# A change to a kernel

A Trainium2 kernel in raw Bass. Each change is traced through the code before it is run; then its result is given, and at the end why.

## The inputs

From the reference program:

~~~python
kernel_name = 'mk_gps_d4_gnn_r16_3df359'
~~~

The reference program's inputs, by name, type and shape:

~~~text
x: float32 [512, 768]
src: int32 [16384]
dst: int32 [16384]
L0_gnn_W1: float32 [768, 6144]
L0_gnn_a_src1: float32 [8, 768]
L0_gnn_a_dst1: float32 [8, 768]
L0_gnn_b1: float32 [6144]
L0_gnn_W2: float32 [6144, 768]
L0_gnn_a_src2: float32 [1, 768]
L0_gnn_a_dst2: float32 [1, 768]
L0_gnn_b2: float32 [768]
L0_mix_ln1_g: float32 [768]
L0_mix_ln1_b: float32 [768]
L0_mix_qkv_w: float32 [768, 2304]
L0_mix_qkv_b: float32 [2304]
L0_mix_w_orf: float32 [12, 64, 384]
L0_mix_proj_w: float32 [768, 768]
L0_mix_proj_b: float32 [768]
L0_mix_ln2_g: float32 [768]
L0_mix_ln2_b: float32 [768]
L0_mix_fc1_w: float32 [768, 3072]
L0_mix_fc1_b: float32 [3072]
L0_mix_fc2_w: float32 [3072, 768]
L0_mix_fc2_b: float32 [768]
L0_ffn_input_ids: int32 [1, 128]
L0_ffn_gate_w: float32 [768, 8]
L0_ffn_gate_bias: float32 [8]
L0_ffn_w1: float32 [8, 768, 192]
L0_ffn_w2: float32 [8, 192, 768]
L0_ffn_w3: float32 [8, 768, 192]
L0_ffn_w1s: float32 [768, 192]
L0_ffn_w2s: float32 [192, 768]
L0_ffn_w3s: float32 [768, 192]
L1_gnn_W1: float32 [768, 768]
L1_gnn_a_src1: float32 [8, 96]
L1_gnn_a_dst1: float32 [8, 96]
L1_gnn_b1: float32 [768]
L1_gnn_W2: float32 [768, 768]
L1_gnn_a_src2: float32 [1, 768]
L1_gnn_a_dst2: float32 [1, 768]
L1_gnn_b2: float32 [768]
L1_mix_ln_gamma: float32 [768]
L1_mix_ln_beta: float32 [768]
L1_mix_w_qkv: float32 [2304, 768]
L1_mix_w_proj: float32 [768, 768]
L1_mix_b_proj: float32 [768]
L1_ffn_fc1_w: float32 [192, 768]
L1_ffn_fc1_b: float32 [192]
L1_ffn_fc2_w: float32 [768, 192]
L1_ffn_fc2_b: float32 [768]
L1_ffn_gate_pair: float32 [6, 2, 768]
L1_ffn_atom_in_w: float32 [5, 192, 768]
L1_ffn_atom_in_b: float32 [5, 192]
L1_ffn_atom_out_w: float32 [5, 768, 192]
L1_ffn_atom_out_b: float32 [5, 768]
L1_ffn_balance_bias: float32 [6, 2]
L2_gnn_W: float32 [768, 768]
L2_gnn_b: float32 [768]
L2_mix_Wq: float32 [768, 768]
L2_mix_bq: float32 [768]
L2_mix_Wk: float32 [768, 768]
L2_mix_bk: float32 [768]
L2_mix_Wv: float32 [768, 768]
L2_mix_bv: float32 [768]
L2_mix_Wo: float32 [768, 768]
L2_mix_bo: float32 [768]
L2_ffn_shared_gate: float32 [768, 1536]
L2_ffn_shared_up: float32 [768, 1536]
L2_ffn_shared_down: float32 [1536, 768]
L2_ffn_routed_gate: float32 [3, 768, 1536]
L2_ffn_routed_up: float32 [3, 768, 1536]
L2_ffn_routed_down: float32 [3, 1536, 768]
L2_ffn_router_w: float32 [768, 3]
L2_ffn_routing_bias: float32 [3]
L3_gnn_W: float32 [768, 768]
L3_gnn_b: float32 [768]
L3_mix_qkv_w: float32 [768, 2304]
L3_mix_qkv_b: float32 [2304]
L3_mix_proj_w: float32 [768, 768]
L3_mix_proj_b: float32 [768]
L3_mix_fc1_w: float32 [768, 3072]
L3_mix_fc1_b: float32 [3072]
L3_mix_fc2_w: float32 [3072, 768]
L3_mix_fc2_b: float32 [768]
L3_mix_ln1_w: float32 [768]
L3_mix_ln1_b: float32 [768]
L3_mix_ln2_w: float32 [768]
L3_mix_ln2_b: float32 [768]
L3_ffn_router_w: float32 [768, 8]
L3_ffn_w1: float32 [8, 768, 192]
L3_ffn_b1: float32 [8, 192]
L3_ffn_w2: float32 [8, 192, 768]
L3_ffn_b2: float32 [8, 768]
~~~

## The kernel

This version passes the check below. Parts that the changes do not touch are left out, as marked.

~~~python
from contextlib import ExitStack, contextmanager
import concourse.bass as bass
import numpy as np
from concourse import mybir
F32 = mybir.dt.float32
F32R = mybir.dt.float32r
BF16 = mybir.dt.bfloat16
I32 = mybir.dt.int32
I16 = mybir.dt.int16
ALU = mybir.AluOpType
ACT = mybir.ActivationFunctionType
AX_X = mybir.AxisListType.X
P = 128
N = 512
D = 768
KC = D // P
NT = N // P
# ... lines 18 to 25 left out
NCLS = 6
# ... lines 27 to 53 left out
    def due(self, sem, k=1):
        n = self.seen[sem.name] = self.seen.get(sem.name, 0) + k
        return n if self.i is None else self.i * self.per.get(sem.name, 0) + n
# ... lines 57 to 59 left out
    def step(self, ins):
        ins.then_inc(self.own, 1)
        self.eng.wait_ge(self.own, self.due(self.own))
# ... lines 63 to 66 left out
        before, held = dict(self.seen), dict(self.pending)
# ... lines 68 to 83 left out
    "experts0/act": {"dve_to_act": 6, "tile_for_act": 6, "bank_free_by_act0": 1, "bank_free_by_act1": 1,
        "bank_free_by_act2": 1, "bank_free_by_act3": 1, "bank_free_by_act4": 1, "bank_free_by_act5": 1},
    "experts0/dve": {"tile_for_dve": 18, "bank_free_by_dve0": 2, "bank_free_by_dve1": 2, "bank_free_by_dve2": 2,
        "bank_free_by_dve3": 2, "bank_free_by_dve4": 2, "bank_free_by_dve5": 2, "act_to_dve": 6,
        "bank_free_by_dve6": 6},
# ... lines 89 to 94 left out
    "attention1/act": {"dve_to_act": 6, "tile_for_act": 2, "bank_free_by_act3": 1, "bank_free_by_act0": 1},
# ... lines 96 to 113 left out
    "attention2/act": {"dve_to_act": 6, "tile_for_act": 2, "bank_free_by_act3": 1, "bank_free_by_act0": 1},
    "experts2/act": {"dve_to_act": 6, "tile_for_act": 6, "bank_free_by_act3": 1, "bank_free_by_act4": 1,
        "bank_free_by_act5": 1, "bank_free_by_act0": 1, "bank_free_by_act1": 1, "bank_free_by_act2": 1},
    "attention3/act": {"dve_to_act": 6, "tile_for_act": 2, "bank_free_by_act3": 1, "bank_free_by_act0": 1},
# ... lines 118 to 121 left out
    "experts2/dve": {"tile_for_dve": 13, "bank_free_by_dve0": 2, "bank_free_by_dve1": 2, "bank_free_by_dve2": 2,
        "bank_free_by_dve3": 2, "bank_free_by_dve4": 2, "bank_free_by_dve5": 2, "act_to_dve": 6,
        "bank_free_by_dve6": 1},
# ... lines 125 to 127 left out
    "mlp3/dve": {"tile_for_dve": 6, "bank_free_by_dve0": 1, "bank_free_by_dve1": 1, "bank_free_by_dve2": 1,
        "bank_free_by_dve3": 1, "bank_free_by_dve4": 1, "bank_free_by_dve5": 1, "act_to_dve": 6},
}
def build(nc, t, out, only=None, LOOP_EVENTS={}):
# ... lines 132 to 140 left out
    with ctx:
# ... lines 142 to 150 left out
        scr = sb("scr", [P, KC, N])
        aux = sb("aux", [P, 4, N])
        with ExitStack() as s:
            A, B, H = ((sb(f"{n}_hi", [P, KC, N], F32R, s), sb(f"{n}_lo", [P, KC, N], F32R, s)) for n in "ABH")
        exp_02, head_f, exp_1 = ((sb(f"{n}_0", [P, KC, N]), sb(f"{n}_1", [P, KC, N])) for n in ("exp_02", "head_f", "exp_1"))
        with ExitStack() as s:
            x_n = sb("x_n", [P, NT, D], F32R, s)
        w1_ring = sb("w1_ring", [P, 4, D])
# ... lines 159 to 162 left out
        row = sb("row", [P, N])
# ... lines 164 to 169 left out
        counts = sb("counts", [P, NT, N], I16)
        no_edge = sb("no_edge", [P, NT, N], BF16)
        junk = sb("junk", [1, 16])
        ident = sb("ident", [P, P])
        ones = sb("ones", [P, P])
        ones_r = sb("ones_r", [P, P], F32R)
        ones_b = sb("ones_b", [P, 2], BF16)
        nv = sb("nv", [P, 16, NT])
        al = sb("al", [P, 2, NT, GAT])
        with ExitStack() as s:
            e_hi = sb("e_hi", [P, NT, N], F32R, s)
            e_lo = sb("e_lo", [P, NT, N], F32R, s)
# ... lines 182 to 198 left out
        with ExitStack() as s:
            k_n = sb("k_n", [P, 2, NT, P], F32, s)
            v_n = sb("v_n", [P, 2, NT, P + 2], F32, s)
            q_t = sb("q_t", [P, 2, N], F32, s)
# ... lines 203 to 205 left out
        with ExitStack() as s:
            gate_s = sb("gate_s", [P, 12, NT, 8], F32, s)
            comb_n = sb("comb_n", [P, NT, 16], F32, s)
            with ExitStack() as s2:
                comb_t = sb("comb_t", [16, N], F32, s2)
# ... lines 211 to 214 left out
                atom_b = sb("atom_b", [ATOMS, D], F32, s2)
                route = sb("route", [ATOMS, 12], F32, s2)
                cls_w = sb("cls_w", [ATOMS, 8], F32, s2)
                rt = sb("rt", [P, 6, 32], F32, s2)
# ... lines 219 to 224 stand in the diff
        def w1_slot(n):
            return w1_ring[:, n] if n < 4 else w1_last[:, :]
        W1_RING, W1_EARLY = 5, 7
        def w1_blocks_at(slot):
            n = W1_EARLY + slot + sum(1 for u in range(slot) if u % 7 == 6)
            return [m for m in ((n, n + 1) if slot % 7 == 6 else (n,)) if m < GAT * KC]
        def v_at(group, m):
            u = 4 * group + m
            v = w1_ring[:, :, :].rearrange("p a d -> p (a d)")[:, u * 396:u * 396 + 396] if u < 7 else scr[:, 2, 0:396]
# ... lines 234 to 244 left out
        raw_used = sem("raw_used")
        tile_for = {"act": sem("tile_for_act"), "dve": sem("tile_for_dve")}
        bank_free = {r: [sem(f"bank_free_by_{r}{b}") for b in range(8)] for r in ("act", "dve")}
        act_to_dve, act_to_pe = sem("act_to_dve"), sem("act_to_pe")
        dve_to_act, dve_to_pe = sem("dve_to_act"), sem("dve_to_pe")
# ... lines 250 to 278 left out
        def _(pool):
            pool.memset(ident[:, :], 0.0).then_inc(pool_done, 1)
# ... lines 281 to 283 left out
            pool.iota(iota[:, :], pattern=[[1, N]], base=0, channel_multiplier=0).then_inc(setup_done, 1)
            pool.memset(ones[:, :], 1.0).then_inc(setup_done, 1)
            pool.memset(ones_r[:, :].bitcast(F32), 1.0).then_inc(setup_done, 1)
            pool.memset(ones_b[:, :], 1.0).then_inc(setup_done, 1)
            pool.memset(nv[:, :, :], 0.0).then_inc(setup_done, 1)
# ... lines 289 to 304 left out
        def _(pe):
            S = Side(pe, "pe", None, LOOP_EVENTS)
            S.pending = {}
            def use(b):
                if S.pending.get(b):
                    reader = S.pending.pop(b)
                    pe.wait_ge(bank_free[reader][b], S.due(bank_free[reader][b]))
            def done(mm, b, reader):
                mm.then_inc(tile_for[reader], 1)
                S.pending[b] = reader
# ... lines 315 to 317 left out
            def blocks_used(n=1, last=True):
# ... lines 319 to 321 left out
                pe.matmul(ps[0:2, 7, 0:2], ones_b[:, :], ones_b[:, :], start=True, stop=True,
                          skip_group_check=True).then_inc(w_used, n)
            def whole_block(turn, b):
                pe.wait_ge(raw_in[b], turn * 16 + 16)
            def whole_block_used():
                pe.matmul(ps[0:2, 7, 0:2], ones_b[:, :], ones_b[:, :], start=True, stop=True,
                          skip_group_check=True).then_inc(raw_used, 1)
# ... lines 329 to 337 left out
            def tile_t(b, g, j, X, reader, chunks=range(KC), c0=0, c1=N, since=None):
                use(b)
                for n, k in enumerate(chunks):
                    if since:
                        pe.wait_ge(dve_to_pe, since[k])
# ... lines 343 to 347 left out
            def turn_t(X, reader, since=None, last=True, staged=False, after=None):
                if since:
                    blocks(3)
                    if staged:
                        pe.wait_ge(dve_to_pe, since[2])
                    for j in range(3):
                        use(j)
                    for k in range(KC):
                        pe.wait_ge(dve_to_pe, since[k])
# ... lines 357 to 370 left out
            def turn_n(X, reader, mid=None, since=None, last=True):
                if since:
                    blocks(3)
                    for m in range(NT):
                        use(m)
                    for k in range(KC):
                        pe.wait_ge(dve_to_pe, since[k])
                        for m in range(NT):
                            c = slice(m * P, m * P + P)
                            mm = mm3(ps[:, m, 0:384].rearrange("p (j c) -> p j c", j=3), X[0][:, k, c], X[1][:, k, c],
                                     w_hi[:, 0, :, k], w_lo[:, 0, :, k], k == 0, k == KC - 1)
                            if k == KC - 1:
                                done(mm, m, reader)
                    if mid:
                        mid(0, NT - 1)
                    blocks_used(3, False)
                for g in range(1 if since else 0, 2):
                    blocks(3)
                    for m in range(NT):
                        b = (4 * g + m) % 6
                        use(b)
                        o = ps[:, b, 0:384].rearrange("p (j c) -> p j c", j=3)
                        c = slice(m * P, m * P + P)
                        for k in range(KC):
                            mm3_ = mm3(o, X[0][:, k, c], X[1][:, k, c], w_hi[:, g, :, k], w_lo[:, g, :, k],
                                       k == 0, k == KC - 1)
                        done(mm3_, b, reader)
# ... lines 398 to 406 stand in the diff
                                 e_hi[:, m], e_lo[:, m], m == 0, m == NT - 1)
                    done(mm, j, reader)
            def norm(since=None):
                use(6)
                for j in range(KC):
                    if since:
                        pe.wait_ge(dve_to_pe, since[j])
                    elif j in S.pending:
                        pe.wait_ge(bank_free["dve"][j], S.seen.get(bank_free["dve"][j].name, 0) + 1)
                    mm = pe.matmul(ps[:, 6], ones[:, :], norm_src[0][:, j], start=j == 0, stop=j == KC - 1,
                                   skip_group_check=True)
                done(mm, 6, "dve")
                use(7)
                for j in range(KC):
                    pe.wait_ge(act_to_pe, S.due(act_to_pe))
                    mm = pe.matmul(ps[:, 7], ones[:, :], aux[:, j % 4], start=j == 0, stop=j == KC - 1,
                                   skip_group_check=True)
# ... lines 424 to 426 left out
                normed[:] = chunks_due()
# ... lines 428 to 450 left out
            norm_src, normed = [x], [0] * KC
# ... lines 452 to 461 left out
            def gat_den():
                use(6)
                for m in range(NT):
                    pe.wait_ge(dve_to_pe, S.due(dve_to_pe))
                    pe.matmul(ps[:, 6], ones_r[:, :], e_hi[:, m], start=m == 0, stop=False, skip_group_check=True)
                    mm = pe.matmul(ps[:, 6], ones_r[:, :], e_lo[:, m], start=False, stop=m == NT - 1,
                                   skip_group_check=True)
# ... lines 469 to 494 left out
            def head_den():
                use(7)
                for m in range(NT):
                    pe.wait_ge(e_split, S.due(e_split))
                    pe.matmul(ps[:, 7], ones_r[:, :], e_hi[:, m], start=m == 0, stop=False, skip_group_check=True)
                    mm = pe.matmul(ps[:, 7], ones_r[:, :], e_lo[:, m], start=False, stop=m == NT - 1,
                                   skip_group_check=True)
# ... lines 502 to 560 left out
            def linear_attention(X, what):
                with S.loop(what, 3) as i:
                    for g in range(2):
                        blocks(2)
                        for m in range(NT):
# ... lines 566 to 570 left out
                            for k in range(KC):
                                if g == m == 0:
                                    pe.wait_ge(dve_to_pe, normed[k])
# ... lines 574 to 581 left out
                    for g in range(2):
                        pe.wait_ge(dve_to_pe, S.due(dve_to_pe))
                        use(6 + g)
                        for m in range(NT):
                            mm = pe.matmul(ps[:, 6 + g, 0:P + 2], k_n[:, g, m], v_n[:, g, m], start=m == 0, stop=m == NT - 1,
                                           skip_group_check=True)
# ... lines 588 to 597 left out
            def performer(X):
                block, turn_of = [0], [0]
                def values(group):
                    g = block[0] // 3
                    blocks(3)
                    for m in range(NT):
# ... lines 604 to 606 left out
                        for k in range(KC):
                            if group == m == 0:
                                pe.wait_ge(dve_to_pe, normed[k])
# ... lines 610 to 631 left out
                def keys_values(c, h):
                    use(6)
                    for r in range(3):
                        for m in range(NT):
                            mm = pe.matmul(ps[:, 6, r * 68:r * 68 + 66], k_feat[:, m, r * P:r * P + P],
                                           v_at(c // 3, m)[:, 2 * (c % 3) + h], start=m == 0, stop=m == NT - 1,
                                           skip_group_check=True)
# ... lines 639 to 673 left out
            def router_t(X, c0, n):
                use(6)
                for k in range(KC):
                    pe.wait_ge(dve_to_pe, normed[k])
# ... lines 678 to 714 left out
            def transposes(src, reader, dst_tile_free=True):
                for j in range(KC):
                    use(j)
                    for m in range(NT):
                        mm = pe.transpose(ps[:, j, m * P:m * P + P], src(m, j), ident[:, :])
# ... lines 720 to 729 stand in the diff
                        b = (4 * g + m) % 6
                        use(b)
                        for c in range(3):
                            mm = pe.transpose(ps[:, b, c * P:c * P + P], src[:, 3 * g + c, m * P:m * P + P], ident[:, :])
# ... lines 734 to 736 left out
            for e in range(EC):
                pe.wait_ge(hot_made, e + 1)
                for m in range(NT):
                    mm = pe.matmul(ps[:, m], hot[:, e % 4, 0, m * P:m * P + P], hot[:, e % 4, 1, :], start=e == 0,
                                   stop=e == EC - 1, skip_group_check=True)
# ... lines 742 to 746 left out
            for m in range(NT):
                use(4 + m % 2)
                for k in range(NT):
                    mm = pe.transpose(ps[:, 4 + m % 2, k * P:k * P + P], aux[:, k, m * P:m * P + P], ident[:, :])
# ... lines 751 to 820 left out
            plain = norm_twice()
# ... lines 822 to 852 left out
            if part("ffn1"):
# ... lines 854 to 861 left out
                for n in range(2):
                    for f in range(KC):
# ... lines 864 to 867 left out
                        for k in range(KC):
                            if q == 0:
                                pe.wait_ge(dve_to_pe, normed[k])
                            mm = pe.matmul(ps[:, f, c], raw[:, f // 3, f % 3, k], acc[:, k, c], start=k == 0,
                                           stop=k == KC - 1, skip_group_check=True)
# ... lines 873 to 875 left out
                for n in range(2):
                    for f in range(KC):
                        whole_block(turn + 2 + n, f)
                        if n == 0:
                            use(f)
                            for k in range(2):
                                if f == 0:
                                    pe.wait_ge(act_to_pe, S.due(act_to_pe))
                                mm = pe.matmul(ps[:, f], raw[:, f // 3, f % 3, k], scr[:, k], start=k == 0, stop=k == 1,
                                               skip_group_check=True)
                            done(mm, f, "dve")
                            if f == 0:
                                use(6)
                        o = ps[:, 6, (6 * n + f) * 8:(6 * n + f) * 8 + 8]
                        for k in range(2, KC) if n == 0 else range(KC):
# ... lines 891 to 896 stand in the diff
                done(mm, 6, "dve")
# ... lines 898 to 906 stand in the diff
                norm_of(x)
                router_t(A, R2, 3)
                experts(A, "experts2", 8, False)
            norm_src[0] = x
            plain = norm_twice()
# ... lines 912 to 920 stand in the diff
            if part("ffn3"):
                norm_of(x)
                router_t(A, R3, 8)
                to_nodes(acc)
                pe.wait_ge(dve_to_pe, S.due(dve_to_pe))
                use(6)
                for m in range(NT):
                    for k in range(m + 1):
                        mm = pe.matmul(ps[:, 6, m * 8:m * 8 + 8], tri[:, 0:P] if k == m else ones[:, :], gate_s[:, 7, k],
                                       start=k == 0, stop=k == m, skip_group_check=True)
                done(mm, 6, "dve")
                pe.wait_ge(dve_to_pe, S.due(dve_to_pe))
                for j in range(KC):
                    use(j)
                    for h in range(2):
                        bn = B[h][:, :, :].rearrange("p k n -> p (k n)").rearrange("p (m d) -> p m d", m=NT)
                        for m in range(NT):
                            mm = pe.matmul(ps[:, j], bn[:, m, j * P:j * P + P], e_hi[:, m], start=h == 0 and m == 0,
                                           stop=h == 1 and m == NT - 1, skip_group_check=True)
# ... lines 940 to 955 left out
                for n in range(3):
                    if n == 0:
                        pe.wait_ge(act_to_pe, S.due(act_to_pe))
                    for f in range(KC):
                        whole_block(turn + 3 + n, f)
                        use(f)
                        for e in range(3 * n, min(3 * n + 3, 8)):
                            for h in range(2):
                                k, q = 2 * (e - 3 * n) + h, 2 * e + h
                                mm = pe.matmul(ps[:, f, e * 64:e * 64 + 64], raw[:, f // 3, f % 3, k],
                                               hidden[:, q // 8, q % 8 * 64:q % 8 * 64 + 64], start=h == 0, stop=h == 1,
                                               skip_group_check=True)
# ... lines 968 to 980 left out
        def _(act):
# ... lines 982 to 984 left out
            def freed(ins, b):
                ins.then_inc(bank_free["act"][b], 1)
                act.wait_ge(bank_free["act"][b], S.due(bank_free["act"][b]))
            def mark(sem):
                marks[0] = (marks[0] + 1) % 7
                act.activation(junk[:, marks[0]:marks[0] + 1], ones[0:1, 0:1], ACT.Copy).then_inc(sem, 1)
# ... lines 991 to 997 left out
            def col(name, n=0):
                c = COL[name] + n
                return cols[:, c:c + 1] if isinstance(c, int) else cols[:, bass.ds(c, 1)]
            def high(dst, src):
                act.wait_ge(dve_to_act, S.due(dve_to_act))
                act.copy(dst, src).then_inc(act_to_dve, 1)
            def norm(src, dst, X, beta=None):
# ... lines 1005 to 1010 left out
                act.activation(row[:, :], row[:, :], ACT.Sqrt).then_inc(act_to_dve, 1)
                if X:
                    for j in range(KC):
                        act.wait_ge(dve_to_act, S.due(dve_to_act))
                        bias = {"bias": col(beta, j)} if beta else {}
                        act.activation(X[0][:, j], dst[:, j], ACT.Identity, **bias).then_inc(act_to_dve, 1)
            def norm_twice(beta):
# ... lines 1018 to 1025 left out
                act.activation(row[:, :], row[:, :], ACT.Sqrt).then_inc(act_to_dve, 1)
                for j in range(KC):
                    act.wait_ge(dve_to_act, S.due(dve_to_act))
                    act.activation(B[0][:, j], acc[:, j], ACT.Identity, bias=col(beta, j)).then_inc(act_to_dve, 1)
                for j in range(KC):
                    act.wait_ge(dve_to_act, S.due(dve_to_act))
                    act.activation(A[0][:, j], acc[:, j], ACT.Identity).then_inc(act_to_dve, 1)
            def features_n():
                sn = scr[:, :, :].rearrange("p k n -> p (k n)").rearrange("p (m d) -> p m d", m=NT)
                bn = B[0][:, :, :].rearrange("p k n -> p (k n)").rearrange("p (m d) -> p m d", m=NT)
                for g in range(2):
                    for m in range(NT):
                        c = slice(384 * g, 384 * g + 384)
                        b = (4 * g + m) % 6
                        act.wait_ge(tile_for["act"], S.due(tile_for["act"]))
                        freed(act.copy(sn[:, m, c], ps[:, b, 0:384]), b)
                        act.copy(bn[:, m, c], sn[:, m, c]).then_inc(act_to_dve, 1)
# ... lines 1043 to 1057 left out
            def head_output(bias, from_psum=False):
                for s in range(KC + 1):
# ... lines 1060 to 1074 left out
                    if s >= 1:
                        act.wait_ge(dve_to_act, S.due(dve_to_act))
                        act.activation(H[0][:, s - 1], scr[:, s - 1], ACT.Identity, bias=-1.0).then_inc(act_to_dve, 1)
# ... lines 1078 to 1099 left out
            def gelu_turn(i, slots=True):
                for j in range(KC):
                    act.wait_ge(tile_for["act"], S.due(tile_for["act"]))
                    S.step(act.activation(ps[:, j], ps[:, j], ACT.Gelu_apprx_tanh, bias=col("L0_mix_fc1_b", i * KC + j)))
                    act.copy(H[0][:, j], ps[:, j]).then_inc(act_to_dve, 1)
# ... lines 1105 to 1109 left out
            def head_high(m):
                act.wait_ge(e_raw, S.due(e_raw))
                act.copy(e_hi[:, m], scr[:, m]).then_inc(exps_made, 1)
# ... lines 1113 to 1127 left out
            def aggregate_high():
                for j in range(KC):
                    act.wait_ge(dve_to_act, S.due(dve_to_act))
                    act.copy(B[0][:, j], ps[:, j]).then_inc(act_to_dve, 1)
            def head_elu(h):
                for s in range(KC + 1):
                    if s < KC:
# ... lines 1135 to 1137 left out
                        act.activation(ps[:, s], ps[:, s], ACT.Relu, bias=b).then_inc(act_to_dve, 1)
                    if s >= 1:
                        act.wait_ge(dve_to_act, S.due(dve_to_act))
                        act.activation(H[0][:, s - 1], ps[:, s - 1], ACT.Identity, bias=-1.0).then_inc(act_to_dve, 1)
# ... lines 1142 to 1197 left out
            def gelu_mlp(what, bias, func):
                with S.loop(what, 4) as i:
                    for j in range(KC):
                        act.wait_ge(tile_for["act"], S.due(tile_for["act"]))
                        S.step(act.activation(ps[:, j], ps[:, j], func, bias=col(bias, i * KC + j)))
                        act.copy(H[0][:, j], ps[:, j]).then_inc(act_to_dve, 1)
# ... lines 1204 to 1227 left out
            if "mix0" in parts:
# ... lines 1229 to 1237 left out
                act.copy(u_hi[:, :, :], u_all[:, :, :]).then_inc(u_high, 1)
# ... lines 1239 to 1252 left out
                for m in range(NT):
                    act.copy(bn[:, m], an[:, m]).then_inc(act_to_dve, 1)
# ... lines 1255 to 1271 left out
            if "gnn1" in parts:
# ... lines 1273 to 1293 left out
                head_output(lambda j: col("L1_gnn_b1", j), True)
                load_rows(ROW_L1B)
                act.wait_ge(dve_to_act, S.due(dve_to_act))
                features_n()
                edge_weights()
            if "ffn1" in parts:
# ... lines 1300 to 1306 left out
                for q in range(12):
                    act.wait_ge(tile_for["act"], S.due(tile_for["act"]))
                    b = col("L1_ffn_in_b", q)
                    if q < 2:
                        freed(act.activation(scr[:, q], ps[:, q], ACT.Gelu, bias=b), q)
                        mark(act_to_pe)
# ... lines 1313 to 1329 stand in the diff
            if "ffn2" in parts:
                norm(x, acc, A)
                act.wait_ge(dve_to_act, S.due(dve_to_act))
                act.activation(gate_s[:, 2, :, 0:3], gate_s[:, 1, :, 0:3], ACT.Exp, scale=-1.0).then_inc(act_to_dve, 1)
                act.dma_start(sel[0:16, :], t["sel2"]).then_inc(sel_in, 16)
                experts("experts2", 8)
            norm_twice("L3_mix_ln1_b")
            if "mix3" in parts:
# ... lines 1338 to 1344 stand in the diff
            if "ffn3" in parts:
                def nodes_high():
                    bn = B[0][:, :, :].rearrange("p k n -> p (k n)").rearrange("p (m d) -> p m d", m=NT)
                    for g in range(2):
                        for m in range(NT):
                            act.wait_ge(tile_for["act"], S.due(tile_for["act"]))
                            act.copy(bn[:, m, 384 * g:384 * g + 384], ps[:, (4 * g + m) % 6, 0:384])\
                               .then_inc(act_to_dve, 1)
                norm(x, acc, A)
# ... lines 1354 to 1357 left out
                for j in range(KC):
                    act.wait_ge(tile_for["act"], S.due(tile_for["act"]))
                    freed(act.copy(acc[:, j], ps[:, j]), j)
                    mark(act_to_pe)
                for q in range(16):
                    act.wait_ge(tile_for["act"], S.due(tile_for["act"]))
                    c, c0 = slice(q % 8 * 64, q % 8 * 64 + 64), 64 * (q // 2)
                    freed(act.activation(hidden[:, q // 8, c], ps[:, q % 6, c0:c0 + 64], ACT.Gelu_apprx_tanh,
                                         bias=col("L3_ffn_b1", q)), q % 6)
# ... lines 1367 to 1375 left out
                for m in range(NT):
                    act.wait_ge(tile_for["act"], S.due(tile_for["act"]))
                    act.copy(e_hi[:, m], ps[:, m]).then_inc(act_to_dve, 1)
# ... lines 1379 to 1383 left out
        def _(dve):
# ... lines 1385 to 1388 left out
            def freed(ins, b):
                ins.then_inc(bank_free["dve"][b], 1)
                dve.wait_ge(bank_free["dve"][b], S.due(bank_free["dve"][b]))
            def mark(sem):
                marks[0] = (marks[0] + 1) % 7
                dve.memset(junk[:, 8 + marks[0]:9 + marks[0]], 0.0).then_inc(sem, 1)
            def col(name, n=0):
                c = COL[name] + n
                return cols[:, c:c + 1] if isinstance(c, int) else cols[:, bass.ds(c, 1)]
            def low(X, j, v, beta=None):
                dve.wait_ge(act_to_dve, S.due(act_to_dve))
                if beta:
                    dve.scalar_tensor_tensor(out=X[1][:, j], in0=v, scalar=col(beta, j), in1=X[0][:, j], op0=ALU.add,
                                             op1=ALU.subtract).then_inc(dve_to_pe, 1)
                    return
                dve.tensor_tensor(X[1][:, j], v, X[0][:, j], ALU.subtract).then_inc(dve_to_pe, 1)
# ... lines 1405 to 1429 left out
            def norm_twice(src, eps, eps_2, gamma, beta):
# ... lines 1431 to 1453 left out
                for j in range(KC):
                    dve.tensor_tensor(acc[:, j], scr[:, j], row[:, :], ALU.mult).then_inc(dve_to_act, 1)
# ... lines 1456 to 1458 left out
            def first_norm(e):
# ... lines 1460 to 1477 left out
                if e == 39:
                    freed(dve.tensor_scalar(row[:, :], ps[:, 7], eps_inv, eps, ALU.mult, ALU.add), 7)
                    mark(dve_to_act)
                if e == 46:
                    dve.wait_ge(act_to_dve, S.due(act_to_dve))
                    S.step(dve.reciprocal(row_2, row_2))
                    dve.wait_ge(act_to_dve, S.due(act_to_dve))
                j = (e - 50) // 3
                if e % 3 == 2 and 0 <= j < KC:
                    dve.scalar_tensor_tensor(out=acc[:, j], in0=scr[:, j], scalar=col("L0_mix_ln1_g", j), in1=row_2,
# ... lines 1488 to 1491 left out
                if e == 72:
                    S.step(dve.reciprocal(row[:, :], row[:, :]))
                j = (e - 76) // 3
                if e % 3 == 1 and 0 <= j < KC:
                    dve.tensor_tensor(acc[:, j], scr[:, j], row[:, :], ALU.mult).then_inc(dve_to_act, 1)
                j = (e - 78) // 3
                if e % 3 == 0 and 0 <= j < KC:
                    low(A, j, acc[:, j])
            sn = scr[:, :, :].rearrange("p k n -> p (k n)").rearrange("p (m d) -> p m d", m=NT)
# ... lines 1501 to 1512 stand in the diff
                spare = edge_w[0][:, :, :].rearrange("p m n -> p (m n)")[:, 0:D]
                for r in range(2):
                    for m in range(NT):
                        S.step(dve.tensor_tensor_reduce(spare, src[:, m], rows[:, r], 1.0, 0.0, ALU.mult, ALU.add,
                                                        nv[:, r, m:m + 1]))
# ... lines 1518 to 1520 left out
            def diagonals(v, block):
                dve.tensor_tensor(aux[:, :, block * P:block * P + P], ident[:, :].unsqueeze(1).to_broadcast([P, NT, P]),
                                  v.unsqueeze(2).to_broadcast([P, NT, P]), ALU.mult).then_inc(dve_to_pe, 1)
            def source_row(u=0):
                diagonals(nv[:, 8 * u], 2 * u)
            def target_rows(u=0, spare=aux):
                src, tgt, most, src_02, total, top, row_1, row_02 = (nv[:, 8 * u + n] for n in range(8))
# ... lines 1528 to 1540 left out
            def edge_weights():
                def low_e(m):
                    dve.tensor_tensor(e_lo[:, m], scr[:, m], e_hi[:, m], ALU.subtract).then_inc(dve_to_pe, 1)
# ... lines 1544 to 1559 left out
            def head_output(from_psum=False):
                for s in range(KC + 2):
# ... lines 1562 to 1571 left out
                    if s >= 2:
                        j = s - 2
                        dve.wait_ge(act_to_dve, S.due(act_to_dve))
                        dve.scalar_tensor_tensor(out=H[1][:, j], in0=scr[:, j], scalar=-1.0, in1=H[0][:, j], op0=ALU.add,
                                                 op1=ALU.subtract).then_inc(dve_to_pe, 1)
# ... lines 1577 to 1610 left out
            def head_low(m):
                if m != NT - 2:
                    dve.wait_ge(exps_made, S.due(exps_made))
                dve.tensor_tensor(e_lo[:, m], scr[:, m], e_hi[:, m], ALU.subtract).then_inc(e_split, 1)
# ... lines 1615 to 1622 left out
            def aggregated():
                for s in range(KC + 1):
                    if s < KC:
                        dve.wait_ge(tile_for["dve"], S.due(tile_for["dve"]))
                        dve.tensor_tensor(ps[:, s], ps[:, s], row[:, :], ALU.mult).then_inc(dve_to_act, 1)
# ... lines 1628 to 1630 left out
            def head_elu(between):
                for s in range(KC + 1):
# ... lines 1633 to 1636 left out
                    if s >= 1:
                        dve.wait_ge(act_to_dve, S.due(act_to_dve))
                        freed(dve.scalar_tensor_tensor(out=H[1][:, s - 1], in0=ps[:, s - 1], scalar=-1.0, in1=H[0][:, s - 1],
                                                       op0=ALU.add, op1=ALU.subtract), s - 1)
                    if s == 3:
                        between()
            def head_out(h, t):
                g, m = divmod(t, NT)
                b = t % 6
                c = slice(384 * g, 384 * g + 384)
# ... lines 1647 to 1651 left out
            def add_n(g, tiles=range(NT)):
                for m in tiles:
                    b = (4 * g + m) % 6
                    c = slice(384 * g, 384 * g + 384)
                    dve.wait_ge(tile_for["dve"], S.due(tile_for["dve"]))
                    freed(dve.tensor_tensor(accn[:, m, c], ps[:, b, 0:384], accn[:, m, c], ALU.add), b)
            def add_t(dst, bias=None):
                for j in range(KC):
                    dve.wait_ge(tile_for["dve"], S.due(tile_for["dve"]))
                    if bias:
                        ins = dve.scalar_tensor_tensor(out=dst[:, j], in0=ps[:, j], scalar=col(bias, j), in1=dst[:, j],
                                                       op0=ALU.add, op1=ALU.add)
# ... lines 1664 to 1669 stand in the diff
                    S.step(dve.tensor_tensor(scr[:, j], ps[:, j], row[:, :], ALU.mult))
                    freed(dve.scalar_tensor_tensor(out=x[:, j], in0=scr[:, j], scalar=col(bias, j), in1=x[:, j],
                                                   op0=ALU.add, op1=ALU.add), j)
            def performer():
# ... lines 1674 to 1682 left out
                def query_or_key(c, b):
# ... lines 1684 to 1686 left out
                    freed(dve.tensor_scalar(scr[:, b], ps[:, b], col("L0_mix_qkv_b", c + (KC if b else 0)), scale, ALU.add,
# ... lines 1688 to 1703 left out
                def out_low(c):
                    dve.wait_ge(act_to_dve, S.due(act_to_dve))
                    dve.tensor_tensor(H[1][:, c], aux[:, 3], H[0][:, c], ALU.subtract).then_inc(dve_to_pe, 1)
# ... lines 1707 to 1736 left out
            def linear_attention(what, eps):
# ... lines 1738 to 1743 left out
                with S.loop(what, 3) as i:
# ... lines 1745 to 1776 left out
                    for g in range(2):
                        dve.wait_ge(act_to_dve, S.due(act_to_dve))
                        f = bass.ds(2 * i + g, 1)
                        dve.tensor_tensor(H[1][:, f].rearrange("p o n -> p (o n)"), aux[:, 2 + g],
                                          H[0][:, f].rearrange("p o n -> p (o n)"), ALU.subtract).then_inc(dve_to_pe, 1)
# ... lines 1782 to 1791 left out
            def experts(what, n, limit, per_chunk, periods):
                with S.loop(what, n) as i:
# ... lines 1794 to 1798 left out
                    for j in range(KC):
                        if per_chunk:
                            clamped(j, j, limit)
                        else:
                            dve.wait_ge(tile_for["dve"], S.due(tile_for["dve"]))
                            freed(dve.tensor_tensor(scr[:, j], scr[:, j], ps[:, j], ALU.mult), j)
                            dve.tensor_tensor(scr[:, j], scr[:, j], row[:, :], ALU.mult).then_inc(dve_to_act, 1)
# ... lines 1806 to 1864 left out
            for m in range(NT):
                dve.tensor_copy(aux[:, m], ps[:, m]).then_inc(bank_free["dve"][m], 1)
                dve.wait_ge(bank_free["dve"][m], S.due(bank_free["dve"][m]))
                dve.tensor_copy(counts[:, m], aux[:, m]).then_inc(dve_to_pe, 1)
# ... lines 1869 to 1871 left out
            if "mix0" in parts:
# ... lines 1873 to 1888 left out
                dve.tensor_tensor(u_lo[:, :, :], u_all[:, :, :], u_hi[:, :, :], ALU.subtract).then_inc(u_split, 1)
# ... lines 1890 to 2016 left out
            if "ffn1" in parts:
# ... lines 2018 to 2035 left out
                S.step(dve.tensor_tensor(lg, lg, rt[:, 1, 24:30].unsqueeze(2).to_broadcast([P, NCLS, 2]), ALU.mult))
                S.step(dve.tensor_tensor(rt[:, 0, 0:12], rt[:, 0, 0:12], vecs[:, V_BAL:V_BAL + 12], ALU.add))
                S.step(dve.tensor_tensor(rt[:, 4, 0:6], lg[:, :, 1], lg[:, :, 0], ALU.subtract))
# ... lines 2039 to 2042 left out
                S.step(dve.reciprocal(rt[:, 3, 0:6], rt[:, 3, 0:6]))
# ... lines 2044 to 2046 left out
                S.step(dve.tensor_tensor(w[:, :, 0], rt[:, 3, 0:6], w[:, :, 1], ALU.subtract))
# ... lines 2048 to 2052 left out
                dve.wait_ge(act_to_dve, S.due(act_to_dve))
                hid = scr[:, 2, 0:80].rearrange("p (a h n) -> p a h n", a=ATOMS, h=2)
                wei = scr[:, 3, 0:80].rearrange("p (a h n) -> p a h n", a=ATOMS, h=2)
                for n in range(NCLS):
                    for r in range(2):
# ... lines 2058 to 2067 stand in the diff
                                            ps[:, 6, o:o + 48].rearrange("p (f n) -> p f n", n=8)[:, :, 0:NCLS], ALU.add)
# ... lines 2069 to 2103 stand in the diff
            if "ffn2" in parts:
                norm(x, acc, A, 1e-5)
                numbers()
                router_logits(3)
                for m in range(NT):
# ... lines 2109 to 2111 left out
                S.step(dve.tensor_scalar(gate_s[:, 6, :, 0:3], gate_s[:, 2, :, 0:3], 1.0, None, ALU.add))
                S.step(dve.reciprocal(gate_s[:, 6, :, 0:3], gate_s[:, 6, :, 0:3]))
                S.step(dve.tensor_copy(gate_s[:, 10, :, 0:3], gate_s[:, 6, :, 0:3]))
                combine(3, gate_s[:, 6, :, 0:3], gate_s[:, 10, :, 0:3])
                experts("experts2", 8, 0.0, False, 8)
# ... lines 2117 to 2125 stand in the diff
            if "ffn3" in parts:
                def nodes_low():
                    for g in range(2):
                        for m in range(NT):
                            c = slice(384 * g, 384 * g + 384)
                            b = (4 * g + m) % 6
                            dve.wait_ge(act_to_dve, S.due(act_to_dve))
                            freed(dve.tensor_tensor(bn[1][:, m, c], ps[:, b, 0:384], bn[0][:, m, c], ALU.subtract), b)
                norm(x, acc, A, 1e-5)
# ... lines 2135 to 2137 left out
                S.step(dve.tensor_reduce(nv[:, 11], gate_s[:, 0], AX_X, ALU.max))
                dve.tensor_tensor(gate_s[:, 1], gate_s[:, 0], nv[:, 11, :].unsqueeze(2).to_broadcast(wide), ALU.subtract)\
                   .then_inc(dve_to_act, 1)
                dve.wait_ge(act_to_dve, S.due(act_to_dve))
                S.step(dve.tensor_reduce(nv[:, 12], gate_s[:, 2], AX_X, ALU.add))
                S.step(dve.reciprocal(nv[:, 12], nv[:, 12]))
# ... lines 2144 to 2319 left out
~~~

## The check

Each version is built for the chip and then run in the instruction-level simulator with its race detector on. The run must end, and the outputs must be finite and agree with the reference within bounds. A version can fail by a data race, a semaphore race, a deadlock, NaN or inf, wrong values, a read of memory that it has not written, or a refusal by the build. The simulator fills memory that was never written with NaN and refuses most reads of bytes that still belong to an earlier tile. The race detector takes semaphore waits and drains, with what follows from them, as order. Queue order serves between TensorE's matmuls and transposes, except in the row-tile case below; on another engine it does not order a compute instruction's write after an earlier compute instruction's read, whatever the distance. It also counts as data races, when nothing orders them, two engines on one PSUM bank and 32-partition quadrant, reads included; two matmuls from different row tiles of one tiling mode into one bank and quadrant; and two Pool instructions in which different Q7 cores both read or both write the same 16 partitions, the cores being counted from each operand's start partition. A wait on an engine's compute instruction covers its earlier compute instructions. Most reads of SBUF or PSUM bytes last written under another tensor's name are refused, padding included.

## Change 1, to the kernel above

~~~diff
--- before.py
+++ after.py
@@ -219,6 +219,8 @@
         ps = ctx.enter_context(nc.psum_tensor("ps", [P, 8, N], F32))
         scr_n = scr[:, :, :].rearrange("p k n -> p (k n)").rearrange("p (m d) -> p m d", m=NT)
         hidden = exp_1[0]
+        counts_f = exp_02[0]
+        spread = w1_ring[:, :, :].rearrange("p a d -> p (a d)")[:, 0:NT * N].rearrange("p (m n) -> p m n", m=NT)
         elu_exp = exp_02[1]
         x_n_lo = A[0][:, :, :].rearrange("p k n -> p (k n)").rearrange("p (m d) -> p m d", m=NT)
         diag = scr[:, 4:6].rearrange("p a n -> p (a n)").rearrange("p (m c) -> p m c", m=NT)
@@ -398,9 +400,11 @@
                         if mid:
                             mid(g, m)
                     blocks_used(3, last and g == 1)
-            def graph_t(reader):
+            def graph_t(reader, halves=False):
                 hn = [B[h][:, :, :].rearrange("p k n -> p (k n)").rearrange("p (m d) -> p m d", m=NT) for h in range(2)]
                 for j in range(KC):
+                    if halves and j % 3 == 0:
+                        pe.wait_ge(dve_to_pe, S.due(dve_to_pe))
                     use(j)
                     for m in range(NT):
                         mm = mm3(ps[:, j], hn[0][:, m, j * P:j * P + P], hn[1][:, m, j * P:j * P + P],
@@ -720,10 +724,10 @@
                     done(mm, j, reader)
             def degrees():
                 pe.wait_ge(dve_to_pe, S.due(dve_to_pe))
-                use(6)
-                for m in range(NT):
-                    mm = pe.matmul(ps[:, 6], ones[:, :], aux[:, m], start=m == 0, stop=m == NT - 1, skip_group_check=True)
-                done(mm, 6, "dve")
+                use(0)
+                for m in range(NT):
+                    mm = pe.matmul(ps[:, 0], ones[:, :], counts_f[:, m], start=m == 0, stop=m == NT - 1, skip_group_check=True)
+                done(mm, 0, "dve")
             def to_nodes(src):
                 for g in range(2):
                     for m in range(NT):
@@ -891,6 +895,8 @@
                             mm = pe.matmul(o, raw[:, f // 3, f % 3, k], scr[:, 3, (6 * n + k) * 8 - 16:(6 * n + k) * 8 - 8],
                                            start=k == (2 if n == 0 else 0), stop=k == KC - 1, skip_group_check=True)
                         whole_block_used()
+                        if (n, f) == (1, 0):
+                            degrees()
                 for f in range(KC):
                     mm = pe.matmul(ps[:, 6, 96 + f * 8:104 + f * 8], atom_b[:, f * P:f * P + P], cls_w[:, :], start=True,
                                    stop=True, skip_group_check=True)
@@ -898,9 +904,8 @@
             if ran("gnn2") or ran("mix2"):
                 norm_of(x)
             if part("gnn2"):
-                turn_n(A, "act", lambda g, m: degrees() if (g, m) == (0, NT - 1) else None, normed)
-                pe.wait_ge(dve_to_pe, S.due(dve_to_pe))
-                graph_t("dve")
+                turn_n(A, "act", since=normed)
+                graph_t("dve", True)
             if part("mix2"):
                 turn_t(H, "dve", linear_attention(A, "attention2"))
             if part("ffn2"):
@@ -912,9 +917,8 @@
             if part("mix3"):
                 turn_t(H, "dve", linear_attention(B, "attention3"))
             if part("gnn3"):
-                turn_n(A, "act", lambda g, m: degrees() if (g, m) == (0, NT - 1) else None, plain)
-                pe.wait_ge(dve_to_pe, S.due(dve_to_pe))
-                graph_t("dve")
+                turn_n(A, "act", since=plain)
+                graph_t("dve", True)
             if part("mlp3"):
                 norm_of(acc)
                 gelu_mlp(B, "mlp3")
@@ -1313,17 +1317,16 @@
                     else:
                         freed(act.activation(scr[:, 2, q * 8 - 16:q * 8 - 8], ps[:, q % 6, 0:8], ACT.Gelu, bias=b), q % 6)
                 mark(act_to_dve)
-            def gcn():
                 act.wait_ge(dve_to_act, S.due(dve_to_act))
                 act.activation(row[:, :], row[:, :], ACT.Sqrt).then_inc(act_to_dve, 1)
-                for m in range(NT):
-                    high(e_hi[:, m], scr[:, m])
-                act.wait_ge(dve_to_act, S.due(dve_to_act))
-                features_n()
+            def spread_high():
+                for m in range(NT):
+                    act.copy(e_hi[:, m], spread[:, m]).then_inc(act_to_dve, 1)
             if "gnn2" in parts or "mix2" in parts:
                 norm(x, acc, A)
             if "gnn2" in parts:
-                gcn()
+                spread_high()
+                features_n()
             if "mix2" in parts:
                 load_rows(ROW_KV2)
                 linear_attention("attention2", "L2_mix_bq")
@@ -1338,7 +1341,8 @@
                 load_rows(ROW_KV3)
                 linear_attention("attention3", "L3_mix_qkv_b")
             if "gnn3" in parts:
-                gcn()
+                spread_high()
+                features_n()
             if "mlp3" in parts:
                 norm(acc, scr, B, "L3_mix_ln2_b")
                 gelu_mlp("mlp3", "L3_mix_fc1_b", ACT.Gelu)
@@ -1501,12 +1505,14 @@
             accn = acc[:, :, :].rearrange("p k n -> p (k n)").rearrange("p (m d) -> p m d", m=NT)
             bn = [B[h][:, :, :].rearrange("p k n -> p (k n)").rearrange("p (m d) -> p m d", m=NT) for h in range(2)]
             flat = aux[:, :, :].rearrange("p a n -> p (a n)")
-            def features_n():
+            def features_n(marked=False):
                 for g in range(2):
                     for m in range(NT):
                         c = slice(384 * g, 384 * g + 384)
                         dve.wait_ge(act_to_dve, S.due(act_to_dve))
                         ins = dve.tensor_tensor(bn[1][:, m, c], sn[:, m, c], bn[0][:, m, c], ALU.subtract)
+                    if marked:
+                        ins.then_inc(dve_to_pe, 1)
                 return ins
             def terms(src):
                 dve.wait_ge(rows_in, S.due(rows_in, 16))
@@ -1664,6 +1670,30 @@
                     else:
                         ins = dve.tensor_tensor(dst[:, j], ps[:, j], dst[:, j], ALU.add)
                     freed(ins, j)
+            def degrees():
+                for m in range(NT):
+                    S.step(dve.tensor_copy(counts_f[:, m], counts[:, m]))
+                    c = slice(m * P, m * P + P)
+                    ins = dve.tensor_tensor(counts_f[:, m, c], counts_f[:, m, c], ident[:, :], ALU.add)
+                ins.then_inc(dve_to_pe, 1)
+                for j in range(KC):
+                    patches(j)
+                dve.wait_ge(tile_for["dve"], S.due(tile_for["dve"]))
+                freed(dve.tensor_copy(row[:, :], ps[:, 0]), 0)
+                mark(dve_to_act)
+                dve.wait_ge(act_to_dve, S.due(act_to_dve))
+                S.step(dve.reciprocal(row[:, :], row[:, :]))
+                for m in range(NT):
+                    S.step(dve.tensor_tensor_reduce(scr[:, 5, 0:P], ident[:, :], row[:, m * P:m * P + P], 1.0, 0.0, ALU.mult,
+                                                    ALU.add, nv[:, 14, m:m + 1]))
+                for m in range(NT):
+                    ins = dve.scalar_tensor_tensor(out=spread[:, m], in0=counts_f[:, m], scalar=nv[:, 14, m:m + 1], in1=row[:, :],
+                                                   op0=ALU.mult, op1=ALU.mult)
+                S.step(ins)
+            def patches(j):
+                dve.wait_ge(tile_for["dve"], S.due(tile_for["dve"]))
+                freed(dve.scalar_tensor_tensor(out=x[:, j, NCLS:N], in0=ps[:, j, NCLS:N], scalar=col("L1_ffn_fc2_b", j),
+                                               in1=x[:, j, NCLS:N], op0=ALU.add, op1=ALU.add), j)
             def gat_sum(bias):
                 for j in range(KC):
                     dve.wait_ge(tile_for["dve"], S.due(tile_for["dve"]))
@@ -2058,10 +2088,7 @@
                         of, to = PAIRS[n][r], PAIRS[n][1 - r]
                         ins = dve.tensor_scalar(wei[:, to, :, n:n + 1], hid[:, of, :, n:n + 1], w[:, n, r:r + 1], None, ALU.mult)
                 ins.then_inc(dve_to_pe, 1)
-                for j in range(KC):
-                    dve.wait_ge(tile_for["dve"], S.due(tile_for["dve"]))
-                    freed(dve.scalar_tensor_tensor(out=x[:, j, NCLS:N], in0=ps[:, j, NCLS:N], scalar=col("L1_ffn_fc2_b", j),
-                                                   in1=x[:, j, NCLS:N], op0=ALU.add, op1=ALU.add), j)
+                degrees()
                 dve.wait_ge(tile_for["dve"], S.due(tile_for["dve"]))
                 for r, o in enumerate((0, 48, 96)):
                     ins = dve.tensor_tensor(x[:, :, 0:NCLS], x[:, :, 0:NCLS],
@@ -2069,35 +2096,16 @@
                     if r < 2:
                         S.step(ins)
                 freed(ins, 6)
-            def gcn(bias):
-                for m in range(NT):
-                    S.step(dve.tensor_copy(aux[:, m], counts[:, m]))
-                    c = slice(m * P, m * P + P)
-                    S.step(dve.tensor_tensor(aux[:, m, c], aux[:, m, c], ident[:, :], ALU.add))
-                mark(dve_to_pe)
-                dve.wait_ge(tile_for["dve"], S.due(tile_for["dve"]))
-                freed(dve.tensor_copy(row[:, :], ps[:, 6]), 6)
-                mark(dve_to_act)
-                dve.wait_ge(act_to_dve, S.due(act_to_dve))
-                S.step(dve.reciprocal(row[:, :], row[:, :]))
-                for m in range(NT):
-                    S.step(dve.tensor_tensor_reduce(flat_junk, ident[:, :], row[:, m * P:m * P + P], 1.0, 0.0, ALU.mult,
-                                                    ALU.add, nv[:, 14, m:m + 1]))
-                for m in range(NT):
-                    dve.scalar_tensor_tensor(out=scr[:, m], in0=aux[:, m], scalar=nv[:, 14, m:m + 1], in1=row[:, :],
-                                             op0=ALU.mult, op1=ALU.mult).then_inc(dve_to_act, 1)
+            def spread_low():
                 for m in range(NT):
                     dve.wait_ge(act_to_dve, S.due(act_to_dve))
-                    dve.tensor_tensor(e_lo[:, m], scr[:, m], e_hi[:, m], ALU.subtract)
-                mark(dve_to_act)
-                features_n()
-                mark(dve_to_pe)
-                add_t(x, bias)
-            flat_junk = scr[:, 5, 0:P]
+                    dve.tensor_tensor(e_lo[:, m], spread[:, m], e_hi[:, m], ALU.subtract)
             if "gnn2" in parts or "mix2" in parts:
                 norm(x, acc, A, 1e-5)
             if "gnn2" in parts:
-                gcn("L2_gnn_b")
+                spread_low()
+                features_n(marked=True)
+                add_t(x, "L2_gnn_b")
             if "mix2" in parts:
                 linear_attention("attention2", 0.0)
                 add_t(x, "L2_mix_bo")
@@ -2117,9 +2125,11 @@
             norm_twice(x, 1e-5, 1e-8, "L3_mix_ln1_w", "L3_mix_ln1_b")
             if "mix3" in parts:
                 linear_attention("attention3", 0.0)
+                spread_low()
                 add_t(acc, "L3_mix_proj_b")
             if "gnn3" in parts:
-                gcn("L3_gnn_b")
+                features_n(marked=True)
+                add_t(x, "L3_gnn_b")
             if "mlp3" in parts:
                 norm(acc, scr, B, 1e-8, "L3_mix_ln2_w", "L3_mix_ln2_b")
                 gelu_mlp("mlp3", "L3_mix_fc2_b")
~~~

### Trace

1. Hunks in order.
 - Names: `counts_f = exp_02[0]`; `spread` is the first 2048 words of `w1_ring`.
 - PE `graph_t` gains `halves`, with one `dve_to_pe` wait at j=0 and one at j=3.
 - PE `degrees` moves from bank 6 and `aux` to bank 0 and `counts_f`. It is called in ffn1 at (n,f)=(1,0).
 - PE gnn2 and gnn3: `turn_n` without `mid`, then `graph_t("dve", True)`.
 - ACT: the Sqrt of `row` moves to the end of ffn1. `spread_high` does four ungated copies to `e_hi`.
 - DVE: `features_n(marked)` increments `dve_to_pe` after each g. New `degrees` and `patches`; `gcn` is replaced by `spread_low`, which in the fourth layer sits inside mix3.

2. Bytes. `spread` needs 4*512=2048 words of 4*768=3072. `counts_f[:, m]`, m<4, fits in six chunks. The stack holding A, B, H closes before `exp_02`, `head_f`, `exp_1` are made, so `exp_02[0]` appears to lie on `A_hi`. Does ffn1 or a later part lose A? None of the printed ffn1 matmuls reads A: the `raw` blocks are multiplied with `acc` or `scr`. The next write of A is in gnn2's norm (`X[0][:, j]` by ACT), and PE then reads it under A's own name. `counts_f` is read last by DVE before `S.step(ins)` and by PE before DVE's tile wait. ACT's A write follows a `dve_to_act` wait, so the order holds. `plain` A for gnn3 is made after ffn1.

3. Does anything overwrite `spread` before gnn3? `w1_ring` serves the GAT blocks through `w1_slot` and performer values through `v_at`. The parts after ffn1 as printed use `k_n`, `v_n`, `raw`; none names the ring. Its alias `x_n` belongs to the earlier input stage as far as the lines show. The reads are of bytes that DVE wrote under the name `w1_ring`.

4. DVE `degrees`. For m=0: copy, `S.step`, then add `ident` on columns 0..127. For m=3: columns 384..511. The last add increments `dve_to_pe`; a wait on it covers the earlier ones. Could DVE read the last add unfinished in the scaling? Between them lies the wait for the bank-0 tile, which PE made after its `dve_to_pe` wait, so no.

5. PE and DVE counts in ffn1. PE increments `tile_for["dve"]` for f=0..5, then `degrees`, then bank 6: eight. DVE takes six in `patches`, one for `ps[:, 0]`, one for the class adds: the same order. The wei increment comes before the degrees increment. PE's wait for wei is not in the printed loop body; the scr chunk 3 read needs it, and lines 873 to 875 are left out just before. With that wait first, `degrees` takes the next value.

6. Can this deadlock? PE at (1,0) waits for `counts_f`, which DVE writes before any `patches` wait. Then `use(0)` waits for `patches(0)`, whose tile PE finished in n=0. DVE then waits for bank 0's tile, and for ACT's Sqrt, which needs only `mark(dve_to_act)`. No cycle appears. Bank 6 keeps accumulating across the insertion; bank 0's `start` clears only its own bank, as the Trainium skill's PSUM page states of `first_mm`.

7. Bank 0 afterwards. `S.pending[0]` is again "dve". PE `norm` waits for `seen+1` on banks in pending: for bank 0 that is the degrees free, later than `patches(0)`; for 1..5 it is the patches frees. `use(6)` covers the class columns of x. Reading x early is excluded.

8. Scratch. `scr[:, 5, 0:P]` is free of the hidden values (chunks 0, 1), hid (2) and wei (3). Each reduce is stepped. `row` is copied, square-rooted by ACT after `dve_to_act`, reciprocated after `act_to_dve`, and read for all four `spread` tiles before the final step. The next norm overwrites it only then. ACT's pair in ffn1 comes after its `mark(act_to_dve)`, matching DVE's earlier wait for that mark.

9. gnn2. ACT: norm, four `spread_high` increments, eight from `features_n`. DVE: four waits in `spread_low`, eight in `features_n`: aligned. ACT no longer waits at `spread_high`; has `spread` landed? DVE's step precedes its `dve_to_act` increments in the norm, on which ACT waited, so yes. The old wait before `features_n` went too: may ACT write `scr` while the norm reads it? Its first copy waits for a `turn_n` tile, PE having waited for all six `since[k]`, which follow DVE's reads.

10. Halves. After g=0, `bn[1]` columns 0..383 are done, which is j=0..2; after g=1, the rest. The increment covers `e_lo`, and the DVE waits bring `e_hi` and `bn[0]`. Group 1 of `turn_n` uses banks 4, 5, 0, 1; `use(0)` in `graph_t` waits for ACT's second free. Two increments, two waits; the old form also had two.

11. gnn3 is the riskiest: `e_hi` and `e_lo` appear to share a stack region with `k_n`, `v_n`, `q_t`, and are now written straight after the attention loop. Has PE finished reading? DVE's `H[1]` step reads `aux[:, 2 + g]`, the attention result, and waits for ACT's `H[0]`. `H[0]` is made from that result, which follows PE's final product. Lines 588 to 597 and ACT's part of this loop are left out; the data dependence itself implies that PE's completed reads precede both writes. The count is ACT loop, four, eight; DVE loop, four, `add_t`, eight. DVE's wait in `spread_low` needs no PE work, so `add_t` is merely delayed.

12. Other gnn3 order. B is overwritten by `features_n` only after a `turn_n` tile, which covers the earlier PE reads of B. `aux`'s last DVE read precedes the `dve_to_pe` that `turn_t(H)` awaits, so a later ACT write is ordered through the same tile. `x` receives the bias as before.

13. Weighing. Values are unchanged: counts plus identity, scaled twice, computed once and kept. No count mismatch or uncovered access was found. The riskiest access is `spread_high` over the attention tiles, closed by the attention result that ACT must have before its last `H[0]`. The forecast is a pass, with residual doubt in the unprinted loop bodies.

Verdict before the run: it passes the check (chance of passing: 80 in 100).

### Result

The version passed the check. It also gave the right result on a Trainium2 chip.

## Why change 1 passed

A near version failed with a data race:

~~~text
PsumBankConflict: PSUM bank conflict (core 0): DVE READ(ps) and the earlier PE WRITE(ps) both use PSUM bank 7, partitions 0-31, and nothing orders them: the earlier instruction is PE instruction #7233 and engine DVE is only synchronized with PE instructions through #7226.
Prior Instruction I-10867 :  PE Matmult out=[dt.float32@ps_set+3584:[[4096, 2], [1, 2]]] in=[dt.bfloat16@ones_b_set:[[2, 128], [1, 2]], dt.bfloat16@ones_b_set:[[2, 128], [1, 2]]] start_tensor_calc=True stop_tensor_calc=True tile_size=(128, 32) tile_position=(0, 0)  update:S[raw_used]++1
[cut]
~~~

From that version to this one:

~~~diff
--- before.py
+++ after.py
@@ -725,8 +725,8 @@
             def degrees():
                 pe.wait_ge(dve_to_pe, S.due(dve_to_pe))
-                use(7)
-                for m in range(NT):
-                    mm = pe.matmul(ps[:, 7], ones[:, :], counts_f[:, m], start=m == 0, stop=m == NT - 1, skip_group_check=True)
-                done(mm, 7, "dve")
+                use(0)
+                for m in range(NT):
+                    mm = pe.matmul(ps[:, 0], ones[:, :], counts_f[:, m], start=m == 0, stop=m == NT - 1, skip_group_check=True)
+                done(mm, 0, "dve")
             def to_nodes(src):
                 for g in range(2):
@@ -896,5 +896,5 @@
                                            start=k == (2 if n == 0 else 0), stop=k == KC - 1, skip_group_check=True)
                         whole_block_used()
-                        if (n, f) == (0, 2):
+                        if (n, f) == (1, 0):
                             degrees()
                 for f in range(KC):
@@ -1677,8 +1677,8 @@
                     ins = dve.tensor_tensor(counts_f[:, m, c], counts_f[:, m, c], ident[:, :], ALU.add)
                 ins.then_inc(dve_to_pe, 1)
-                for j in range(3):
+                for j in range(KC):
                     patches(j)
                 dve.wait_ge(tile_for["dve"], S.due(tile_for["dve"]))
-                freed(dve.tensor_copy(row[:, :], ps[:, 7]), 7)
+                freed(dve.tensor_copy(row[:, :], ps[:, 0]), 0)
                 mark(dve_to_act)
                 dve.wait_ge(act_to_dve, S.due(act_to_dve))
@@ -2090,6 +2090,4 @@
                 ins.then_inc(dve_to_pe, 1)
                 degrees()
-                for j in range(3, KC):
-                    patches(j)
                 dve.wait_ge(tile_for["dve"], S.due(tile_for["dve"]))
                 for r, o in enumerate((0, 48, 96)):
~~~

The place most easily broken is the degree sum's bank. In this loop `whole_block_used` runs after every raw block and issues `pe.matmul(ps[0:2, 7, 0:2], ...)` with no `use(7)`, so a corner of bank 7 in the quadrant of partitions 0-31 is written whatever DVE is doing. The near version put the sum in bank 7, and DVE copied `ps[:, 7]`. The message names a DVE read and the matmul that updates `raw_used`, synchronised only through #7226 while the writer is #7233. The read is cut, but is likely `dve.tensor_copy(row[:, :], ps[:, 7])`. The gap fits block f=3: two matmuls into its bank, four into bank 6, then the dummy as the seventh, if matmuls are what is numbered.

Here the sum goes to `ps[:, 0]`. `use(0)` waits for `patches(0)`. The later n=1 blocks and class matmuls write bank 6, and the dummies bank 7. The next norm waits for bank 0's new free before reading x. Six `patches` precede the copy, matching the PE tile order.

The rule, that two engines on one bank and quadrant must be ordered, comes from the message and the PSUM skill page, which agree.

The trace in hindsight. The deciding step was 6, with 5 and 7: bank 0 is reused after `use(0)`, the tile order matches (six, one, one: eight), and norm waits for the later free. No step's conclusion is false, but step 6's "keeps accumulating" is loose: each bank 6 group stops at `k == KC - 1` before `degrees()` is called, so bank 6 only holds finished columns across the insertion. The trace did not name the dummy matmuls into bank 7, the hazard the bank choice avoids; step 13 ranks another access as riskiest. Step 2 does not ask about earlier PE reads of A before `counts_f` is written. Steps 3, 5 and 11 rest on left-out lines: the ring's other users, the wait for `wei`, and the attention loop with the overlap of `e_hi`. The check settles those doubts for the simulator, and the stated chip run gave the right result.

To carry over. When a matmul result moves to another PSUM bank, list every PE write to that bank until its reader is done, including dummy matmuls that only raise a semaphore and skip the bank-free wait.
